# A change to a kernel

A Trainium2 kernel in raw Bass. Each change is traced through the code before it is run; then its result is given, and at the end why.

## The inputs

The reference program's inputs, by name, type and shape:

~~~text
L0_attn_x: float32 [2, 1024, 128]
L0_attn_Wg_w: float32 [128, 128]
L0_attn_Wg_b: float32 [128]
L0_attn_Wr_w: float32 [128, 128]
L0_attn_Wr_b: float32 [128]
L0_attn_Wk_w: float32 [128, 128]
L0_attn_Wk_b: float32 [128]
L0_attn_Wv_w: float32 [128, 128]
L0_attn_Wv_b: float32 [128]
L0_attn_Wo_w: float32 [128, 128]
L0_attn_Wo_b: float32 [128]
L0_attn_mg: float32 [128]
L0_attn_mr: float32 [128]
L0_attn_mk: float32 [128]
L0_attn_mv: float32 [128]
L0_attn_w: float32 [16, 8]
L0_attn_u: float32 [16, 8]
L0_ffn_Wqkv: float32 [6, 128, 3072]
L0_ffn_q_scale: float32 [6, 64]
L0_ffn_k_scale: float32 [6, 64]
L0_ffn_Wo: float32 [6, 1024, 128]
L0_ffn_ln_g: float32 [6, 128]
L0_ffn_ln_b: float32 [6, 128]
L0_ffn_W1: float32 [6, 128, 682]
L0_ffn_b1: float32 [6, 682]
L0_ffn_W2: float32 [6, 341, 128]
L0_ffn_b2: float32 [6, 128]
L0_c: float32 [2, 128]
L0_wmod: float32 [128, 768]
L1_attn_w_qkv: float32 [3072, 128]
L1_attn_w_out: float32 [128, 1024]
L1_attn_rel_bias: float32 [255, 16]
L1_ffn_gate_w: float32 [128, 8]
L1_ffn_w1: float32 [8, 128, 512]
L1_ffn_b1: float32 [8, 512]
L1_ffn_w2: float32 [8, 512, 128]
L1_ffn_b2: float32 [8, 128]
L1_c: float32 [2, 128]
L1_wmod: float32 [128, 768]
~~~

## The kernel

This version passes the check below. Parts that the changes do not touch are left out, as marked.

~~~python
from contextlib import ExitStack
import concourse.bass as bass
import concourse.mybir as mybir
F32 = mybir.dt.float32
BF16 = mybir.dt.bfloat16
F32R = mybir.dt.float32r
U32 = mybir.dt.uint32
ALU = mybir.AluOpType
ACT = mybir.ActivationFunctionType
AX = mybir.AxisListType
P = 128
B = 2
N = 1024
TOK = B * N
CH = 512
NCH = TOK // CH
PAD = 33
LAYERS = 6
HEADS = 16
HD = 64
PAIRS = HEADS // 2
WIN = 32
BLK = 128
WPB = BLK // WIN
SLOTS = TOK // BLK
INNER = HEADS * HD
FF = 341
FB = 3
FROWS = [128, 128, FF - 256]
EXPERTS = 8
EF = 512
EFB = EF // P
TB = TOK // P
LN_EPS = 1e-5
def build(nc, A, out):
    with ExitStack() as whole:
        def sb(name, shape, dt=F32, ctx=whole):
            return ctx.enter_context(nc.sbuf_tensor(name, shape, dt))
        def sem(name, ctx=whole):
            return ctx.enter_context(nc.semaphore(name))
        bank = whole.enter_context(nc.psum_tensor("bank", [P, 8, CH], F32))
# ... lines 42 to 44 left out
        ident = sb("ident", [P, P])
        mean_w = sb("mean_w", [P, P])
        eps = sb("eps", [P, 1])
        mod = sb("mod", [P, 2, 6, B])
        gate_a = sb("gate_a", [P, 2, 2, B])
        def x_chunk(c):
            return x_main[:, c // 2, (c % 2) * CH:(c % 2 + 1) * CH]
        def padded(t, c):
            return t[:, c // 2, PAD + (c % 2) * CH:PAD + (c % 2 + 1) * CH]
# ... lines 54 to 56 left out
def time_mixing_and_local(nc, A, sb, sem, bank, ident, mean_w, eps, x_main, h_in, h_mid, mod, gate_a):
    ALL = LAYERS * SLOTS
    PAIR = 2 * BLK
    CHUNKS = ALL // 2
    BLOCKS = SLOTS // 2
    WCH = 6
    WS = 10
    with ExitStack() as ctx:
        def buf(name, shape, dt=F32):
            return sb(f"lt_{name}", shape, dt, ctx=ctx)
        w_high = buf("w_high", [P, WS, CH], F32R)
        w_low = buf("w_low", [P, WS, CH], F32R)
# ... lines 69 to 78 left out
        center_w = buf("center_w", [P, P])
# ... lines 80 to 103 left out
        SV = (0, 1, 2)
        TURN = (3, 4, 5, 6)
        STAT = 7
# ... lines 107 to 113 left out
        S = type("S", (), sems)
# ... lines 115 to 120 left out
        STEPS = range(-4, ALL + 6)
        PARTS = 5
# ... lines 123 to 127 left out
        def batches(u):
            return (u,) if u < B else range(B)
        def last_flat(t, u):
            return t[:, 0:CH if u < B + 1 else PAIR]
# ... lines 132 to 142 left out
        T = type("T", (), t_sems)
# ... lines 144 to 155 left out
        stat = rows(prob[:, :, :, :, :].rearrange("p a h b k -> p (a h b k)"), NCH)
        mixed = v[:, :, :, :, :].rearrange("p r w h d -> p (r w h d)").rearrange("p (r i n) -> p r i n", r=2, i=4)
        diff, key = (rows(q_t[:, i, :, :].rearrange("p h t -> p (h t)"), 2) for i in range(2))
        acc = rows(prob_t[:, :, :, :].rearrange("p r h t -> p (r h t)"), NCH)
# ... lines 160 to 164 left out
        KEY, VALUE = (0, 0, 0, 0), (1, 1, 1, 1)
        RECEIVE, GATE = (2, 2, 0, 0), (3, 3, 1, 1)
        GROUP_MEAN, GROUP_VAR = (4, 4, 2, 2), (5, 5, 7, 7)
        OUTPUT, SECOND_VAR = (6, 6, 0, 0), (3, 3, 1, 1)
# ... lines 169 to 389 left out
                def split_low(k):
                    pool.wait_ge(S.w_high, k + 1)
                    pool.tensor_tensor(w_low[:, k % WS, :], w_raw[:, k % 2, :], w_high[:, k % WS, :].bitcast(F32),
                                       ALU.subtract).then_inc(S.w_low, 1)
# ... lines 394 to 587 left out
                def center(c):
                    pe.wait_ge(S.f_x, 32 * (c + 1))
                    if c >= 1:
                        pe.wait_ge(S.f_scaled, c)
                    pe.matmul(bank[:, STAT, 0:PAIR], center_w[:, :], f_x[:, :, :].rearrange("p b t -> p (b t)"),
                              start=True, stop=True).then_inc(S.f_mean, 1)
                def variance(c):
                    pe.wait_ge(S.f_squared, c + 1)
                    pe.matmul(bank[:, STAT, PAIR:2 * PAIR], mean_w[:, :], f_squares[:, :], start=True, stop=True)\
                      .then_inc(S.f_var, 1)
                def up(c, j):
                    r, m = c // BLOCKS % 2, FROWS[j]
                    if j == 0:
                        pe.wait_ge(S.f_normed, c + 1)
                    wait_free(pe, "up", c, j)
                    o = bank[0:m, turn_bank("up", c, j), :]
                    pe.matmul(o[:, 0:PAIR], w_1[:, r, FF + j * P:FF + j * P + m], f_norm[:, :], start=True, stop=True)
                    pe.matmul(o[:, PAIR:2 * PAIR], w_1[:, r, j * P:j * P + m], f_norm[:, :], start=True, stop=True)\
                      .then_inc(S.up, 1)
                def down(c):
                    pe.wait_ge(S.hidden, FB * (c + 1))
                    wait_free(pe, "down", c, 0)
                    for j in range(FB):
                        m = FROWS[j]
                        mm = pe.matmul(bank[:, turn_bank("down", c, 0), 0:PAIR], w_2[0:m, c // BLOCKS % 2, j, :],
                                       f_hid[0:m, j, :], start=j == 0, stop=j == FB - 1)
                    mm.then_inc(S.down, 1)
# ... lines 615 to 821 left out
                def split_high(k):
                    act.wait_ge(s_w[k % 2], 16 * (k // 2 + 1))
                    wait_place(act, k)
                    act.copy(w_high[:, k % WS, :], w_raw[:, k % 2, :]).then_inc(S.w_high, 1)
# ... lines 826 to 852 left out
                def empty_turned(g, j):
                    if g >= 2 and j == 0:
                        act.wait_ge(S.scores, g - 1)
                    act.wait_ge(S.turned, 4 * g + j + 1)
                    src = bank[:, turn_bank("turn", g, j), :].rearrange("p (h t) -> p h t", t=BLK)
                    if j < 2:
                        dst = q_t[:, g % 2, 4 * j:4 * j + 4, :]
                    else:
                        if j == 2 and has_look(g):
                            act.wait_ge(s_klook[g % 2], 16 * ((BLOCKS - 1) * (g // SLOTS) + g % SLOTS // 2))
                        elif j == 2 and g >= SLOTS:
                            act.wait_ge(S.k_cleared, 2 * (g // SLOTS - 1) + g % 2 + 1)
                        dst = k_t[:, g % 2, 4 * j - 8:4 * j - 4, WIN:WIN + BLK]
                    act.copy(dst, src).then_inc(S.turn_out, 1)
# ... lines 867 to 880 left out
                def square(c):
                    act.wait_ge(S.f_mean, c + 1)
                    act.activation(f_squares[:, :], bank[:, STAT, 0:PAIR], ACT.Square).then_inc(S.f_squared, 1)
                def inverse_dev(c):
                    act.wait_ge(S.f_var, c + 1)
                    act.activation(f_rstd[:, :], bank[:, STAT, PAIR:2 * PAIR], ACT.Ln, bias=eps[:, :]).then_inc(S.f_ln, 1)
                    act.wait_ge(S.f_ln, c + 1)
                    act.activation(f_rstd[:, :], f_rstd[:, :], ACT.Exp, scale=-0.5).then_inc(S.f_rstd, 1)
# ... lines 889 to 1159 left out
                    dve.scalar_tensor_tensor(out=f_hid[0:m, j, :], in0=bank[0:m, turn_bank("up", c, j), PAIR:2 * PAIR],
                                             scalar=lvec[0:m, c // BLOCKS % 2, 3 + j:4 + j], in1=f_gate[0:m, j, :],
                                             op0=ALU.add, op1=ALU.mult).then_inc(S.hidden, 1)
                def finish(c):
                    dve.wait_ge(S.down, c + 1)
                    if c % BLOCKS < BLOCKS - 1:
                        dve.wait_ge(s_x[(c + 1) % 2], 32 * ((c + 1) // 2 + 1))
                    dve.scalar_tensor_tensor(out=block(h_in, c),
                                             in0=bank[:, turn_bank("down", c, 0), 0:PAIR].rearrange("p (b t) -> p b t", b=B),
                                             scalar=lvec[:, c // BLOCKS % 2, 2:3], in1=block(h_mid, c),
                                             op0=ALU.add, op1=ALU.add).then_inc(S.ff_out, 1)
# ... lines 1171 to 1375 left out
def full_attention(nc, A, sb, sem, bank, ident, h_in, padded, x_chunk, mod):
    QB = N // P
    PER = B * QB
    UNITS = PAIRS * PER
    HALVES = PAIRS * B
    UPQ = 4
    QUADS = UNITS // UPQ
    QPH = QB // UPQ
    KB = N // 32
    JW = 256
    JPH = 12
    SCALE = HD ** -0.5
    with ExitStack() as ctx:
        def buf(name, shape, dt=F32):
            return sb(f"fa_{name}", shape, dt, ctx=ctx)
# ... lines 1391 to 1417 left out
        S = type("S", (), sems)
# ... lines 1419 to 1421 left out
        JOBS = ((1, 0), (1, 1), (1, 2), (1, 3), (0, 0), (0, 1), (2, 0), (2, 1), (2, 2), (2, 3), (0, 2), (0, 3))
        LOWS = [j for j in range(JPH) if JOBS[j][0] < 2]
        VALUES = [j for j in range(JPH) if JOBS[j][0] == 2]
# ... lines 1425 to 1472 left out
        STEPS = range(UNITS + 2 * UPQ)
        with nc.Block(no_gpsimd_drain=True) as block:
            @block.sync
            def _(sp):
                def load_w(p):
                    if p >= 2:
                        sp.wait_ge(S.proj, JPH * 2 * (p - 1))
                    sp.dma_start(w[:, p % 2, :, :], A["fa_w"][p]).then_inc(s_w[p % 2], 16)
                def load_w_out(p):
                    if p >= 2:
                        sp.wait_ge(S.out, 2 * UPQ * (p - 1))
                    sp.dma_start(w_out[:, p % 2, :], A["fa_wout"][p]).then_inc(s_wo[p % 2], 16)
                def load_rel(p):
                    if p >= 1:
                        sp.wait_ge(S.rel_low, p)
                    sp.dma_start(rel[:, :, :], A["fa_rel"][p]).then_inc(S.rel_in, 16)
                def place_v(half):
                    sp.wait_ge(S.v_tok, len(VALUES) * (half + 1))
                    if half >= 2:
                        sp.wait_ge(S.av, UPQ * QPH * (half - 1))
                    blocks = v[:, half % 2, :, :].rearrange("p (t i) d -> p t i d", i=UPQ)
                    for i in range(4):
                        for a in range(4):
                            exponents = 3 * (QB * half - 1) + 4 * i + a
                            if exponents > 0:
                                sp.wait_ge(S.probs, exponents)
                            sp.dma_start(blocks[32 * a:32 * a + 32, :, i, :], v_tok[32 * i:32 * i + 32, :, :])\
                              .then_inc(S.v, 16)
                load_w(0)
                sp.dma_start(anti_in[:, :], A["anti"]).then_inc(S.load, 16)
                load_rel(0)
                load_w_out(0)
                load_w(1)
                load_w_out(1)
                place_v(0)
                for half in range(1, HALVES):
                    if half % 2 == 1 and half // 2 + 2 < PAIRS:
                        load_w(half // 2 + 2)
                    place_v(half)
                    if half % 2 == 1 and half // 2 + 1 < PAIRS:
                        load_rel(half // 2 + 1)
                    if half % 2 == 0 and 2 <= half // 2 + 1 < PAIRS:
                        load_w_out(half // 2 + 1)
                sp.wait_ge(S.load, 16)
                for r in range(2):
                    sp.wait_ge(s_w[r], 16 * PAIRS // 2)
                    sp.wait_ge(s_wo[r], 16 * PAIRS // 2)
                sp.wait_ge(S.rel_in, 16 * PAIRS)
                sp.wait_ge(S.v, 256 * HALVES)
            @block.gpsimd
            def _(pool):
                def make_low(j):
                    half, i = j // JPH, j % JPH
                    kind, part = JOBS[i]
                    cols = slice(JW * part, JW * part + JW)
                    n = lows_done(half, LOWS.index(i))
                    pool.wait_ge(S.high, n + 1)
                    pool.tensor_tensor(qk_low[:, kind, half % 2, cols], raw[:, n % 4, :],
                                       qk_high[:, kind, half % 2, cols].bitcast(F32), ALU.subtract).then_inc(S.low, 1)
                def split_rel(p):
                    pool.wait_ge(S.rel_high, p + 1)
                    pool.tensor_tensor(rel_low[:, :, :], rel[:, :, :], rel_high[:, :, :].bitcast(F32), ALU.subtract)\
                        .then_inc(S.rel_low, 1)
                def widen(q):
                    pool.wait_ge(S.inv, q + 1)
                    if q >= 1:
                        pool.wait_ge(S.wide_t, q)
                    pool.tensor_copy(inv_wide[:, :, :, :], inv_sum[:, :, :].unsqueeze(3).to_broadcast([P, 2, UPQ, 32]))\
                        .then_inc(S.wide, 1)
                def divide(q):
                    pool.wait_ge(S.att, q + 1)
                    if q >= 2:
                        pool.wait_ge(S.out, 2 * (q - 1))
                    pool.tensor_tensor(att_t[:, q % 2, :].rearrange("p (u a r) -> p a u r", u=UPQ, a=4),
                                       att[:, :, :].rearrange("p a (u r) -> p a u r", u=UPQ),
                                       inv_all[:, :, :].rearrange("p a (u r) -> p a u r", u=UPQ),
                                       ALU.mult).then_inc(S.att_t, 1)
                def add(n):
                    pool.wait_ge(S.y, n + 1)
                    c = n // 2 % NCH
                    if n >= 2 * NCH:
                        pool.wait_ge(S.x, n - 2 * NCH + 1)
                    x = x_chunk(c)[:, n % 2 * JW:n % 2 * JW + JW]
                    pool.tensor_tensor(x, x, y[:, n % 2, :], ALU.add).then_inc(S.x, 1)
                pool.memset(mean_32[:, :], 1.0 / 32).then_inc(S.mean, 1)
                for i in LOWS:
                    make_low(i)
                for u in STEPS:
                    if u % UPQ == 1:
                        if weighed_at(u) is not None:
                            widen(weighed_at(u))
                        for n in outs_at(u):
                            add(n)
                    if u % UPQ == 3 and weighed_at(u) is not None:
                        divide(weighed_at(u))
                    for j in jobs_at(u):
                        if j % JPH in LOWS:
                            make_low(j)
                    if u % PER == 3 and u // PER < PAIRS:
                        split_rel(u // PER)
                pool.wait_ge(S.x, 2 * QUADS)
# ... lines 1574 to 1770 left out
            def _(dve):
                def ready_rel(p):
                    dve.wait_ge(S.rel_in, 16 * (p + 1))
                    for par in range(2):
                        dve.tensor_scalar(rel[:, par, 0:2 * P - 1], rel[:, par, 0:2 * P - 1], rel[:, par, 2 * P - 1:2 * P],
                                          None, ALU.subtract).then_inc(S.rel, 1)
                    dve.wait_ge(S.rel, 4 * p + 2)
                    for par in range(2):
                        dve.memset(rel[:, par, 2 * P - 1:2 * P], 0.0).then_inc(S.rel, 1)
                def maximum(u):
                    dve.wait_ge(S.scores, u + 1)
                    for par in range(2):
                        if u >= 2:
                            dve.wait_ge(S.probs, 3 * (u - 2) + 1 + 2 * par)
                        dve.tensor_reduce(neg_max[:, u % 2, par:par + 1],
                                          bank[:, 2 * par:2 * par + 2, :].rearrange("p a n -> p (a n)"),
                                          AX.X, ALU.max, negate=True).then_inc(S.negmax, 1)
                def turn(u):
                    q = u // UPQ
                    if u % UPQ == 0 and q >= 2:
                        dve.wait_ge(S.av, UPQ * (q - 1))
                    for par in range(2):
                        dve.wait_ge(S.probs, 3 * u + 1 + 2 * par)
                        dve.transpose(prob_t[:, q % 2, par, u % UPQ, :], prob[:, u % 2, par, :]).then_inc(S.turned, 1)
                def invert(q):
                    r = row_sum[:, q % 2, :, :]
                    dve.wait_ge(S.probs, 3 * UPQ * (q + 1))
                    dve.tensor_tensor(r[:, :, 1:2], r[:, :, 1:2], r[:, :, 2:3], ALU.add).then_inc(S.sums, 1)
                    dve.wait_ge(S.sums, q + 1)
                    if q >= 1:
                        dve.wait_ge(S.wide, q)
                    dve.reciprocal(inv_sum[:, :, :].rearrange("p a u -> p u a"), r[:, :, 0:2]).then_inc(S.inv, 1)
                def turn_inverse(q):
                    dve.wait_ge(S.wide, q + 1)
                    if q >= 1:
                        dve.wait_ge(S.inv_all, q)
                    dve.transpose(inv_t[:, :, :, :].rearrange("p a u r -> p (a u r)"),
                                  inv_wide[:, :, :, :].rearrange("p a u r -> p (a u r)")).then_inc(S.wide_t, 1)
                ready_rel(0)
                maximum(0)
                for u in STEPS:
                    s, q = u % UPQ, weighed_at(u)
                    if u + 1 < UNITS:
                        maximum(u + 1)
                    if u < UNITS:
                        turn(u)
                    if q is not None:
                        if s == 0:
                            invert(q)
                        elif s == 1:
                            turn_inverse(q)
                    if u % PER == 2 and 1 <= u // PER < PAIRS:
                        ready_rel(u // PER)
        nc.all_engine_barrier(sems_to_clear=range(min(numbers), max(numbers) + 1))
def experts(nc, A, sb, sem, bank, ident, mean_w, eps, h_in, x_main, mod, out):
    CHUNKS = EXPERTS * NCH
    with ExitStack() as ctx:
        def buf(name, shape, dt=F32):
            return sb(f"ex_{name}", shape, dt, ctx=ctx)
        center_w = buf("center_w", [P, P])
        stat = buf("stat", [P, NCH, CH])
        gate_w = buf("gate_w", [P, EXPERTS])
        b2_rows = buf("b2_rows", [EXPERTS, P])
        b2 = buf("b2", [P, EXPERTS])
        iota = buf("iota", [P, EXPERTS])
        logits = buf("logits", [P, TB, EXPERTS])
# ... lines 1837 to 1839 left out
        pick = buf("pick", [P, 2, TB, EXPERTS])
        wt = buf("wt", [P, 4, TB])
        cw = buf("cw", [P, TB, EXPERTS])
        cw_t = buf("cw_t", [EXPERTS, TOK])
        cw_all = buf("cw_all", [P, 2, NCH, CH])
        cw_kept = nc.dram_tensor("cw_kept", (EXPERTS, TOK), F32, kind="Internal").ap()
        w1 = buf("w1", [P, 2, EF])
        w1_high = buf("w1_high", [P, 2, EF], F32R)
        w1_low = buf("w1_low", [P, 2, EF], F32R)
        w2 = buf("w2", [P, 2, EFB, P])
        w2_high = buf("w2_high", [P, 2, EFB, P], F32R)
        w2_low = buf("w2_low", [P, 2, EFB, P], F32R)
# ... lines 1852 to 1856 left out
        hid_low = buf("hid_low", [P, 2, EFB, CH], F32R)
        part = buf("part", [P, CH])
        acc = buf("acc", [P, NCH, CH])
        y = buf("y", [P, NCH, 4, P])
        names = ("center mean squared var ln rstd scaled h gate b2 b2_turned b2_out iota w1_even w1_odd w2_even w2_odd b1_even b1_odd h_high h_low w_high w_low logits logits_out top index "
                 "index_f diff exp wt pick cw cw_turned cw_t cw_kept cw_even cw_odd up gelu high_even high_odd hid_low down part added done turned "
                 "y out").split()
        S = type("S", (), {n: sem(f"s_ex_{n}") for n in names})
        s_w1 = (S.w1_even, S.w1_odd)
        s_w2 = (S.w2_even, S.w2_odd)
        s_b1 = (S.b1_even, S.b1_odd)
        s_cw = (S.cw_even, S.cw_odd)
        UP, DOWN = (0, 1, 2, 3), (4, 5)
        def h_chunk(c):
            return h_in[:, c // 2, PAD + (c % 2) * CH:PAD + (c % 2) * CH + CH]
        def x_chunk(c):
            return x_main[:, c // 2, (c % 2) * CH:(c % 2) * CH + CH]
        with nc.Block(no_gpsimd_drain=True) as block:
            @block.sync
            def _(sp):
                def load_expert(e):
                    r = e % 2
                    if e >= 2:
                        sp.wait_ge(S.w_low, 2 * (e - 1))
                        sp.wait_ge(S.gelu, EFB * NCH * (e - 1))
                    sp.dma_start(w1[:, r, :], A["ex_w1"][e]).then_inc(s_w1[r], 16)
                    sp.dma_start(b1[:, r, :], A["ex_b1"][e]).then_inc(s_b1[r], 16)
                    sp.dma_start(w2[:, r, :, :], A["ex_w2"][e]).then_inc(s_w2[r], 16)
                def spread_weights(e):
                    if e >= 2:
                        sp.wait_ge(S.part, NCH * (e - 1))
                    sp.dma_start(cw_all[:, e % 2, :, :].rearrange("p c n -> p (c n)"),
                                 cw_kept[e:e + 1, :].to_broadcast([P, TOK])).then_inc(s_cw[e % 2], 16)
                sp.dma_start(gate_w[:, :], A["gate_w"]).then_inc(S.gate, 16)
                load_expert(0)
                sp.dma_start(iota[:, :], A["iota"]).then_inc(S.iota, 16)
                sp.dma_start(b2_rows[:, :], A["ex_b2"]).then_inc(S.b2, 16)
                load_expert(1)
                sp.wait_ge(S.cw_t, NCH)
                sp.dma_start(cw_kept, cw_t[:, :]).then_inc(S.cw_kept, 16)
                sp.wait_ge(S.cw_kept, 16)
                spread_weights(0)
                spread_weights(1)
                for e in range(2, EXPERTS):
                    load_expert(e)
                    spread_weights(e)
                rows = out.rearrange("b (t p) d -> p (b t) d", p=P)
                for c in range(NCH):
                    sp.wait_ge(S.y, c + 1)
                    sp.dma_start(rows[:, 4 * c:4 * c + 4, :], y[:, c, :, :]).then_inc(S.out, 16)
                for r in range(2):
                    for s in (s_w1, s_w2, s_b1, s_cw):
                        sp.wait_ge(s[r], 16 * EXPERTS // 2)
                for s in (S.gate, S.b2, S.iota):
                    sp.wait_ge(s, 16)
                sp.wait_ge(S.out, 16 * NCH)
            @block.gpsimd
            def _(pool):
                def split_low(e):
                    r = e % 2
                    pool.wait_ge(S.w_high, 2 * e + 1)
                    pool.tensor_tensor(w1_low[:, r, :], w1[:, r, :], w1_high[:, r, :].bitcast(F32), ALU.subtract)\
                        .then_inc(S.w_low, 1)
                    pool.wait_ge(S.w_high, 2 * e + 2)
                    pool.tensor_tensor(w2_low[:, r, :, :], w2[:, r, :, :], w2_high[:, r, :, :].bitcast(F32), ALU.subtract)\
                        .then_inc(S.w_low, 1)
                split_low(0)
                split_low(1)
                for e in range(2, EXPERTS):
                    split_low(e)
            @block.tensor
            def _(pe):
                def up(n):
                    e, c = n // NCH, n % NCH
                    if c == 0:
                        pe.wait_ge(S.w_low, 2 * e + 1)
                    if e == 0:
                        pe.wait_ge(S.h_low, c + 1)
                    if n == 0:
                        pe.wait_ge(S.scaled, NCH)
                    for j in range(EFB):
                        if n >= 1:
                            pe.wait_ge(S.gelu, EFB * (n - 1) + j + 1)
                        o, col = bank[:, UP[j], :], slice(j * P, (j + 1) * P)
                        pe.matmul(o, w1_high[:, e % 2, col], h_high[:, c, :], start=True, stop=False)
                        pe.matmul(o, w1_high[:, e % 2, col], h_low[:, c, :], start=False, stop=False)
                        pe.matmul(o, w1_low[:, e % 2, col], h_high[:, c, :], start=False, stop=True).then_inc(S.up, 1)
                def down(n):
                    e = n // NCH
                    if n % NCH == 0:
                        pe.wait_ge(S.w_low, 2 * e + 2)
                    if n >= 2:
                        pe.wait_ge(S.part, n - 1)
                    o = bank[:, DOWN[n % 2], :]
                    for j in range(EFB):
                        pe.wait_ge((S.high_even, S.high_odd)[j % 2], EFB // 2 * n + j // 2 + 1)
                        pe.matmul(o, w2_high[:, e % 2, j, :], hid_high[:, n % 2, j, :], start=j == 0, stop=False)
                        pe.matmul(o, w2_low[:, e % 2, j, :], hid_high[:, n % 2, j, :], start=False, stop=False)
                        pe.wait_ge(S.hid_low, EFB * n + j + 1)
                        mm = pe.matmul(o, w2_high[:, e % 2, j, :], hid_low[:, n % 2, j, :], start=False, stop=j == EFB - 1)
                    mm.then_inc(S.down, 1)
                def turn_weights():
                    pe.wait_ge(S.cw, 1)
                    pe.wait_ge(S.b2_out, 1)
                    for c in range(NCH):
                        if c >= 2:
                            pe.wait_ge(S.cw_t, c - 1)
                        for i in range(4):
                            mm = pe.transpose(bank[0:EXPERTS, 6 + c % 2, i * P:(i + 1) * P], cw[:, 4 * c + i, :], ident[:, :])
                        mm.then_inc(S.cw_turned, 1)
                def turn_out(c):
                    pe.wait_ge(S.done, c + 1)
                    if c >= 2:
                        pe.wait_ge(S.y, c - 1)
                    for i in range(4):
                        mm = pe.transpose(bank[:, 6 + c % 2, i * P:(i + 1) * P], acc[:, c, i * P:(i + 1) * P], ident[:, :])
                    mm.then_inc(S.turned, 1)
                pe.wait_ge(S.center, 1)
                for c in range(NCH):
                    pe.matmul(bank[:, c, :], center_w[:, :], x_chunk(c), start=True, stop=True).then_inc(S.mean, 1)
                for c in range(NCH):
                    pe.wait_ge(S.squared, c + 1)
                    if c >= 2:
                        pe.wait_ge(S.ln, c - 1)
                    pe.matmul(bank[:, 4 + c % 2, :], mean_w[:, :], stat[:, c, :], start=True, stop=True).then_inc(S.var, 1)
                pe.wait_ge(S.gate, 16)
                for t in range(TB):
                    if t % 4 == 0:
                        pe.wait_ge(S.h, t // 4 + 1)
                    mm = pe.matmul(bank[:, 6, t * EXPERTS:(t + 1) * EXPERTS], h_chunk(t // 4)[:, t % 4 * P:t % 4 * P + P],
                                   gate_w[:, :], start=True, stop=True)
                mm.then_inc(S.logits, 1)
                pe.wait_ge(S.b2, 16)
                pe.transpose(bank[:, 7, 0:EXPERTS], b2_rows[:, :], ident[0:EXPERTS, 0:EXPERTS])\
                  .then_inc(S.b2_turned, 1)
                up(0)
                for n in range(CHUNKS):
                    if n + 1 < CHUNKS:
                        up(n + 1)
                    if n == 0:
                        turn_weights()
                    down(n)
                    if n == CHUNKS - 1:
                        for c in range(NCH):
                            turn_out(c)
            @block.scalar
            def _(act):
                def split_high(e):
                    r = e % 2
                    act.wait_ge(s_w1[r], 16 * (e // 2 + 1))
                    if e >= 2:
                        act.wait_ge(S.up, EFB * NCH * (e - 1))
                    act.copy(w1_high[:, r, :], w1[:, r, :]).then_inc(S.w_high, 1)
                    act.wait_ge(s_w2[r], 16 * (e // 2 + 1))
                    if e >= 2:
                        act.wait_ge(S.down, NCH * (e - 1))
                    act.copy(w2_high[:, r, :, :], w2[:, r, :, :]).then_inc(S.w_high, 1)
                def gelu(n):
                    e, c = n // NCH, n % NCH
                    if c == 0:
                        act.wait_ge(s_b1[e % 2], 16 * (e // 2 + 1))
                    for j in range(EFB):
                        act.wait_ge(S.up, EFB * n + j + 1)
                        if n >= 2:
                            act.wait_ge(S.hid_low, EFB * (n - 2) + j + 1)
                        act.activation(hid[:, n % 2, j, :], bank[:, UP[j], :], ACT.Gelu, bias=b1[:, e % 2, j:j + 1])\
                           .then_inc(S.gelu, 1)
                        if j % 2 == 0:
                            act.wait_ge(S.gelu, EFB * n + j + 1)
                            if n >= 2:
                                act.wait_ge(S.down, n - 1)
                            act.copy(hid_high[:, n % 2, j, :], hid[:, n % 2, j, :]).then_inc(S.high_even, 1)
                def empty_turned(c):
                    act.wait_ge(S.turned, c + 1)
                    act.copy(y[:, c, :, :].rearrange("p t d -> p (t d)"), bank[:, 6 + c % 2, :]).then_inc(S.y, 1)
                act.preload_act_table_set("natural_log_exp_and_others")
                for c in range(NCH):
                    act.wait_ge(S.mean, c + 1)
                    act.activation(stat[:, c, :], bank[:, c, :], ACT.Square).then_inc(S.squared, 1)
                for c in range(NCH):
                    act.wait_ge(S.var, c + 1)
                    act.activation(stat[:, c, :], bank[:, 4 + c % 2, :], ACT.Ln, bias=eps[:, :]).then_inc(S.ln, 1)
                    act.wait_ge(S.ln, c + 1)
                    act.activation(stat[:, c, :], stat[:, c, :], ACT.Exp, scale=-0.5).then_inc(S.rstd, 1)
                split_high(0)
                for c in range(NCH):
                    act.wait_ge(S.h, c + 1)
                    act.copy(h_high[:, c, :], h_chunk(c)).then_inc(S.h_high, 1)
                act.wait_ge(S.diff, 1)
                act.activation(wt[:, 1, :], wt[:, 0, :], ACT.Exp).then_inc(S.exp, 1)
                for n in range(CHUNKS):
                    gelu(n)
                    if n == 1:
                        for c in range(NCH):
                            act.wait_ge(S.cw_turned, c + 1)
                            act.copy(cw_t[:, c * CH:(c + 1) * CH], bank[0:EXPERTS, 6 + c % 2, :]).then_inc(S.cw_t, 1)
                        split_high(1)
                    elif n % NCH == 1 and n // NCH + 1 < EXPERTS:
                        split_high(n // NCH + 1)
                for c in range(NCH):
                    empty_turned(c)
            @block.vector
            def _(dve):
                def route():
                    dve.wait_ge(S.logits, 1)
                    dve.tensor_copy(logits[:, :, :].rearrange("p t e -> p (t e)"), bank[:, 6, 0:TB * EXPERTS])\
                       .then_inc(S.logits_out, 1)
                    dve.wait_ge(S.b2_turned, 1)
                    dve.tensor_copy(b2[:, :], bank[:, 7, 0:EXPERTS]).then_inc(S.b2_out, 1)
                    dve.wait_ge(S.logits_out, 1)
                    for t in range(TB):
                        dve.max(top[:, t, :], logits[:, t, :]).then_inc(S.top, 1)
                    dve.wait_ge(S.top, TB)
                    dve.tensor_tensor(wt[:, 0, :], top[:, :, 1], top[:, :, 0], ALU.subtract).then_inc(S.diff, 1)
                    for t in range(TB):
                        dve.max_index(top_i[:, t, :], top[:, t, :], logits[:, t, :]).then_inc(S.index, 1)
                    dve.wait_ge(S.index, TB)
                    dve.tensor_copy(top_f[:, :, :], top_i[:, :, :]).then_inc(S.index_f, 1)
                    dve.wait_ge(S.exp, 1)
                    dve.tensor_scalar(wt[:, 2, :], wt[:, 1, :], 1.0, None, ALU.add).then_inc(S.wt, 1)
                    dve.wait_ge(S.wt, 1)
                    dve.reciprocal(wt[:, 2, :], wt[:, 2, :]).then_inc(S.wt, 1)
                    dve.wait_ge(S.wt, 2)
                    dve.tensor_tensor(wt[:, 3, :], wt[:, 1, :], wt[:, 2, :], ALU.mult).then_inc(S.wt, 1)
                    dve.wait_ge(S.index_f, 1)
                    dve.wait_ge(S.iota, 16)
                    for k in range(2):
                        dve.tensor_tensor(pick[:, k, :, :], top_f[:, :, k:k + 1].to_broadcast([P, TB, EXPERTS]),
                                          iota[:, :].unsqueeze(1).to_broadcast([P, TB, EXPERTS]), ALU.is_equal)\
                           .then_inc(S.pick, 1)
                    dve.wait_ge(S.wt, 3)
                    dve.wait_ge(S.pick, 2)
                    for k in range(2):
                        dve.tensor_tensor(pick[:, k, :, :], pick[:, k, :, :],
                                          wt[:, 2 + k, :].unsqueeze(2).to_broadcast([P, TB, EXPERTS]), ALU.mult)\
                           .then_inc(S.pick, 1)
                    dve.wait_ge(S.pick, 4)
                    dve.tensor_tensor(cw[:, :, :], pick[:, 0, :, :], pick[:, 1, :, :], ALU.add).then_inc(S.cw, 1)
                def split_hidden(n):
                    for j in range(EFB):
                        if n >= 2 and j == 0:
                            dve.wait_ge(S.down, n - 1)
                        if j % 2 == 0:
                            dve.wait_ge(S.high_even, EFB // 2 * n + j // 2 + 1)
                        else:
                            dve.wait_ge(S.gelu, EFB * n + j + 1)
                            dve.tensor_copy(hid_high[:, n % 2, j, :], hid[:, n % 2, j, :]).then_inc(S.high_odd, 1)
                            dve.wait_ge(S.high_odd, EFB // 2 * n + j // 2 + 1)
                        dve.tensor_tensor(hid_low[:, n % 2, j, :], hid[:, n % 2, j, :], hid_high[:, n % 2, j, :].bitcast(F32),
                                          ALU.subtract).then_inc(S.hid_low, 1)
                def weigh(n):
                    e, c = n // NCH, n % NCH
                    if c == 0:
                        dve.wait_ge(s_cw[e % 2], 16 * (e // 2 + 1))
                    if n == 0:
                        dve.wait_ge(S.b2_out, 1)
                    if n > NCH:
                        dve.wait_ge(S.added, n - NCH)
                    dve.wait_ge(S.down, n + 1)
                    dve.scalar_tensor_tensor(out=acc[:, c, :] if e == 0 else part[:, :], in0=bank[:, DOWN[n % 2], :],
                                             scalar=b2[:, e:e + 1], in1=cw_all[:, e % 2, c, :], op0=ALU.add, op1=ALU.mult)\
                       .then_inc(S.part, 1)
                    if e > 0:
                        dve.wait_ge(S.part, n + 1)
                        dve.tensor_tensor(acc[:, c, :], acc[:, c, :], part[:, :], ALU.add).then_inc(S.added, 1)
                def finish(c):
                    dve.wait_ge(S.added, CHUNKS - 2 * NCH + c + 1)
                    dve.scalar_tensor_tensor(out=acc[:, c, :], in0=acc[:, c, :], scalar=mod[:, 1, 5, c // 2:c // 2 + 1],
                                             in1=x_chunk(c), op0=ALU.mult, op1=ALU.add).then_inc(S.done, 1)
                dve.tensor_tensor(center_w[:, :], ident[:, :], mean_w[:, :], ALU.subtract).then_inc(S.center, 1)
                for c in range(NCH):
                    b = c // 2
                    dve.wait_ge(S.rstd, c + 1)
                    dve.scalar_tensor_tensor(out=stat[:, c, :], in0=bank[:, c, :], scalar=mod[:, 1, 4, b:b + 1],
                                             in1=stat[:, c, :], op0=ALU.mult, op1=ALU.mult).then_inc(S.scaled, 1)
                    dve.wait_ge(S.scaled, c + 1)
                    dve.tensor_scalar(h_chunk(c), stat[:, c, :], mod[:, 1, 3, b:b + 1], None, ALU.add).then_inc(S.h, 1)
                for c in range(NCH):
                    dve.wait_ge(S.h_high, c + 1)
                    dve.tensor_tensor(h_low[:, c, :], h_chunk(c), h_high[:, c, :].bitcast(F32), ALU.subtract).then_inc(S.h_low, 1)
                route()
                split_hidden(0)
                for n in range(CHUNKS):
                    if n + 1 < CHUNKS:
                        split_hidden(n + 1)
                    weigh(n)
                for c in range(NCH):
                    finish(c)
def _constants():
    import numpy as np
    f = np.float32
# ... lines 2148 to 2153 left out
    scale = np.power(base[None, :], power[:, None]).astype(f)
# ... lines 2155 to 2159 left out
    def blocks(a):
        return np.ascontiguousarray(a.reshape(N // P, P, 2 * HD).transpose(1, 0, 2))
# ... lines 2162 to 2168 left out
    return {
# ... lines 2170 to 2172 left out
        "iota": np.tile(np.arange(EXPERTS, dtype=f), (P, 1)),
    }
def _layout(d):
    import numpy as np
    c = np.ascontiguousarray
    def cat(*a):
        return c(np.stack(a, 1))
    def again(a):
        return c(np.concatenate([a, a[-1:]], 0))
    L = d
# ... lines 2183 to 2187 left out
    w2 = np.zeros((LAYERS, P, FB, P), np.float32)
# ... lines 2189 to 2216 left out
def kernel(**inputs):
# ... lines 2218 to 2224 left out
    for name, a in host.items():
        arrays[f"in_{name}_dram"] = _np.ascontiguousarray(a)
        aps[name] = nc.dram_tensor(f"in_{name}_dram", a.shape, _mybir.dt.from_np(a.dtype), kind="ExternalInput").ap()
    o = nc.dram_tensor("out_0_dram", (B, N, P), F32, kind="ExternalOutput").ap()
# ... lines 2229 to 2232 left out
~~~

## The check

Each version is built for the chip and then run in the instruction-level simulator with its race detector on. The run must end, and the outputs must be finite and agree with the reference within bounds. A version can fail by a data race, a semaphore race, a deadlock, NaN or inf, wrong values, a read of memory that it has not written, or a refusal by the build. The simulator fills memory that was never written with NaN and refuses most reads of bytes that still belong to an earlier tile.

## Change 1, to the kernel above

~~~diff
--- before.py
+++ after.py
@@ -1859,7 +1859,7 @@
         acc = buf("acc", [P, NCH, CH])
         y = buf("y", [P, NCH, 4, P])
         names = ("center mean squared var ln rstd scaled h gate b2 b2_turned b2_out iota w1_even w1_odd w2_even w2_odd b1_even b1_odd h_high h_low w_high w_low logits logits_out top index "
-                 "index_f diff exp wt pick cw cw_turned cw_t cw_kept cw_even cw_odd up gelu high_even high_odd hid_low down part added done turned "
+                 "index_f diff exp wt pick cw cw_turned cw_t cw_kept cw_even cw_odd up gelu high_even high_odd hid_low down part added last done turned "
                  "y out").split()
         S = type("S", (), {n: sem(f"s_ex_{n}") for n in names})
         s_w1 = (S.w1_even, S.w1_odd)
@@ -1867,6 +1867,7 @@
         s_b1 = (S.b1_even, S.b1_odd)
         s_cw = (S.cw_even, S.cw_odd)
         UP, DOWN = (0, 1, 2, 3), (4, 5)
+        CENTER, VAR = (4, 5, 6, 7), (0, 1, 2, 3)
         def h_chunk(c):
             return h_in[:, c // 2, PAD + (c % 2) * CH:PAD + (c % 2) * CH + CH]
         def x_chunk(c):
@@ -1901,15 +1902,19 @@
                     load_expert(e)
                     spread_weights(e)
                 rows = out.rearrange("b (t p) d -> p (b t) d", p=P)
-                for c in range(NCH):
+                for c in range(NCH - 1):
                     sp.wait_ge(S.y, c + 1)
                     sp.dma_start(rows[:, 4 * c:4 * c + 4, :], y[:, c, :, :]).then_inc(S.out, 16)
+                c = NCH - 1
+                for i in range(2):
+                    sp.wait_ge(S.y, NCH + i)
+                    sp.dma_start(rows[:, 4 * c + 2 * i:4 * c + 2 * i + 2, :], y[:, c, 2 * i:2 * i + 2, :]).then_inc(S.out, 16)
                 for r in range(2):
                     for s in (s_w1, s_w2, s_b1, s_cw):
                         sp.wait_ge(s[r], 16 * EXPERTS // 2)
                 for s in (S.gate, S.b2, S.iota):
                     sp.wait_ge(s, 16)
-                sp.wait_ge(S.out, 16 * NCH)
+                sp.wait_ge(S.out, 16 * (NCH + 1))
             @block.gpsimd
             def _(pool):
                 def split_low(e):
@@ -1920,23 +1925,30 @@
                     pool.wait_ge(S.w_high, 2 * e + 2)
                     pool.tensor_tensor(w2_low[:, r, :, :], w2[:, r, :, :], w2_high[:, r, :, :].bitcast(F32), ALU.subtract)\
                         .then_inc(S.w_low, 1)
-                split_low(0)
-                split_low(1)
-                for e in range(2, EXPERTS):
+                pool.wait_ge(s_w1[0], 16)
+                pool.tensor_copy(w1_high[:, 0, :], w1[:, 0, :]).then_inc(S.w_high, 1)
+                pool.wait_ge(S.w_high, 1)
+                pool.tensor_tensor(w1_low[:, 0, :], w1[:, 0, :], w1_high[:, 0, :].bitcast(F32), ALU.subtract).then_inc(S.w_low, 1)
+                pool.wait_ge(s_w2[0], 16)
+                pool.tensor_copy(w2_high[:, 0, :, :], w2[:, 0, :, :]).then_inc(S.w_high, 1)
+                pool.wait_ge(S.w_high, 2)
+                pool.tensor_tensor(w2_low[:, 0, :, :], w2[:, 0, :, :], w2_high[:, 0, :, :].bitcast(F32), ALU.subtract)\
+                    .then_inc(S.w_low, 1)
+                for e in range(1, EXPERTS):
                     split_low(e)
             @block.tensor
             def _(pe):
-                def up(n):
+                def up(n, js=range(EFB)):
                     e, c = n // NCH, n % NCH
                     if c == 0:
                         pe.wait_ge(S.w_low, 2 * e + 1)
                     if e == 0:
                         pe.wait_ge(S.h_low, c + 1)
-                    if n == 0:
-                        pe.wait_ge(S.scaled, NCH)
-                    for j in range(EFB):
+                    for j in js:
                         if n >= 1:
                             pe.wait_ge(S.gelu, EFB * (n - 1) + j + 1)
+                        else:
+                            pe.wait_ge(S.ln, j + 1)
                         o, col = bank[:, UP[j], :], slice(j * P, (j + 1) * P)
                         pe.matmul(o, w1_high[:, e % 2, col], h_high[:, c, :], start=True, stop=False)
                         pe.matmul(o, w1_high[:, e % 2, col], h_low[:, c, :], start=False, stop=False)
@@ -1947,6 +1959,10 @@
                         pe.wait_ge(S.w_low, 2 * e + 2)
                     if n >= 2:
                         pe.wait_ge(S.part, n - 1)
+                    elif n == 0:
+                        pe.wait_ge(S.logits_out, 1)
+                    else:
+                        pe.wait_ge(S.b2_out, 1)
                     o = bank[:, DOWN[n % 2], :]
                     for j in range(EFB):
                         pe.wait_ge((S.high_even, S.high_odd)[j % 2], EFB // 2 * n + j // 2 + 1)
@@ -1957,7 +1973,7 @@
                     mm.then_inc(S.down, 1)
                 def turn_weights():
                     pe.wait_ge(S.cw, 1)
-                    pe.wait_ge(S.b2_out, 1)
+                    pe.wait_ge(S.scaled, NCH)
                     for c in range(NCH):
                         if c >= 2:
                             pe.wait_ge(S.cw_t, c - 1)
@@ -1969,36 +1985,47 @@
                     if c >= 2:
                         pe.wait_ge(S.y, c - 1)
                     for i in range(4):
+                        if c == NCH - 1 and i == 2:
+                            pe.wait_ge(S.done, NCH + 1)
                         mm = pe.transpose(bank[:, 6 + c % 2, i * P:(i + 1) * P], acc[:, c, i * P:(i + 1) * P], ident[:, :])
-                    mm.then_inc(S.turned, 1)
+                        if i == 3 or c == NCH - 1 and i == 1:
+                            mm.then_inc(S.turned, 1)
+                def center(c):
+                    pe.matmul(bank[:, CENTER[c], :], center_w[:, :], x_chunk(c), start=True, stop=True).then_inc(S.mean, 1)
+                def variance(c):
+                    pe.wait_ge(S.squared, c + 1)
+                    pe.matmul(bank[:, VAR[c], :], mean_w[:, :], stat[:, c, :], start=True, stop=True).then_inc(S.var, 1)
+                def gate_logits(c):
+                    pe.wait_ge(S.h, c + 1)
+                    for t in range(4 * c, 4 * c + 4):
+                        mm = pe.matmul(bank[:, 4, t * EXPERTS:(t + 1) * EXPERTS], h_chunk(c)[:, t % 4 * P:t % 4 * P + P],
+                                       gate_w[:, :], start=True, stop=True)
+                    mm.then_inc(S.logits, 1)
                 pe.wait_ge(S.center, 1)
+                center(0)
+                center(1)
+                variance(0)
+                center(2)
+                variance(1)
+                center(3)
+                variance(2)
+                variance(3)
+                pe.wait_ge(S.gate, 16)
                 for c in range(NCH):
-                    pe.matmul(bank[:, c, :], center_w[:, :], x_chunk(c), start=True, stop=True).then_inc(S.mean, 1)
-                for c in range(NCH):
-                    pe.wait_ge(S.squared, c + 1)
-                    if c >= 2:
-                        pe.wait_ge(S.ln, c - 1)
-                    pe.matmul(bank[:, 4 + c % 2, :], mean_w[:, :], stat[:, c, :], start=True, stop=True).then_inc(S.var, 1)
-                pe.wait_ge(S.gate, 16)
-                for t in range(TB):
-                    if t % 4 == 0:
-                        pe.wait_ge(S.h, t // 4 + 1)
-                    mm = pe.matmul(bank[:, 6, t * EXPERTS:(t + 1) * EXPERTS], h_chunk(t // 4)[:, t % 4 * P:t % 4 * P + P],
-                                   gate_w[:, :], start=True, stop=True)
-                mm.then_inc(S.logits, 1)
+                    gate_logits(c)
+                    up(0, (c,))
                 pe.wait_ge(S.b2, 16)
-                pe.transpose(bank[:, 7, 0:EXPERTS], b2_rows[:, :], ident[0:EXPERTS, 0:EXPERTS])\
+                pe.transpose(bank[:, 5, 0:EXPERTS], b2_rows[:, :], ident[0:EXPERTS, 0:EXPERTS])\
                   .then_inc(S.b2_turned, 1)
-                up(0)
                 for n in range(CHUNKS):
                     if n + 1 < CHUNKS:
                         up(n + 1)
                     if n == 0:
                         turn_weights()
                     down(n)
-                    if n == CHUNKS - 1:
-                        for c in range(NCH):
-                            turn_out(c)
+                    if n > CHUNKS - NCH:
+                        turn_out(n - (CHUNKS - NCH) - 1)
+                turn_out(NCH - 1)
             @block.scalar
             def _(act):
                 def split_high(e):
@@ -2027,21 +2054,38 @@
                                 act.wait_ge(S.down, n - 1)
                             act.copy(hid_high[:, n % 2, j, :], hid[:, n % 2, j, :]).then_inc(S.high_even, 1)
                 def empty_turned(c):
-                    act.wait_ge(S.turned, c + 1)
-                    act.copy(y[:, c, :, :].rearrange("p t d -> p (t d)"), bank[:, 6 + c % 2, :]).then_inc(S.y, 1)
+                    if c < NCH - 1:
+                        act.wait_ge(S.turned, c + 1)
+                        act.copy(y[:, c, :, :].rearrange("p t d -> p (t d)"), bank[:, 6 + c % 2, :]).then_inc(S.y, 1)
+                        return
+                    for i in range(2):
+                        act.wait_ge(S.turned, c + 1 + i)
+                        act.copy(y[:, c, 2 * i:2 * i + 2, :].rearrange("p t d -> p (t d)"),
+                                 bank[:, 6 + c % 2, 2 * i * P:2 * i * P + 2 * P]).then_inc(S.y, 1)
                 act.preload_act_table_set("natural_log_exp_and_others")
-                for c in range(NCH):
+                def square(c):
                     act.wait_ge(S.mean, c + 1)
-                    act.activation(stat[:, c, :], bank[:, c, :], ACT.Square).then_inc(S.squared, 1)
-                for c in range(NCH):
+                    act.activation(stat[:, c, :], bank[:, CENTER[c], :], ACT.Square).then_inc(S.squared, 1)
+                def inverse_dev(c):
                     act.wait_ge(S.var, c + 1)
-                    act.activation(stat[:, c, :], bank[:, 4 + c % 2, :], ACT.Ln, bias=eps[:, :]).then_inc(S.ln, 1)
+                    act.activation(stat[:, c, :], bank[:, VAR[c], :], ACT.Ln, bias=eps[:, :]).then_inc(S.ln, 1)
                     act.wait_ge(S.ln, c + 1)
                     act.activation(stat[:, c, :], stat[:, c, :], ACT.Exp, scale=-0.5).then_inc(S.rstd, 1)
-                split_high(0)
-                for c in range(NCH):
+                def round_tokens(c):
                     act.wait_ge(S.h, c + 1)
                     act.copy(h_high[:, c, :], h_chunk(c)).then_inc(S.h_high, 1)
+                square(0)
+                square(1)
+                inverse_dev(0)
+                square(2)
+                inverse_dev(1)
+                square(3)
+                round_tokens(0)
+                inverse_dev(2)
+                round_tokens(1)
+                inverse_dev(3)
+                round_tokens(2)
+                round_tokens(3)
                 act.wait_ge(S.diff, 1)
                 act.activation(wt[:, 1, :], wt[:, 0, :], ACT.Exp).then_inc(S.exp, 1)
                 for n in range(CHUNKS):
@@ -2058,11 +2102,11 @@
             @block.vector
             def _(dve):
                 def route():
-                    dve.wait_ge(S.logits, 1)
-                    dve.tensor_copy(logits[:, :, :].rearrange("p t e -> p (t e)"), bank[:, 6, 0:TB * EXPERTS])\
+                    dve.wait_ge(S.logits, NCH)
+                    dve.tensor_copy(logits[:, :, :].rearrange("p t e -> p (t e)"), bank[:, 4, 0:TB * EXPERTS])\
                        .then_inc(S.logits_out, 1)
                     dve.wait_ge(S.b2_turned, 1)
-                    dve.tensor_copy(b2[:, :], bank[:, 7, 0:EXPERTS]).then_inc(S.b2_out, 1)
+                    dve.tensor_copy(b2[:, :], bank[:, 5, 0:EXPERTS]).then_inc(S.b2_out, 1)
                     dve.wait_ge(S.logits_out, 1)
                     for t in range(TB):
                         dve.max(top[:, t, :], logits[:, t, :]).then_inc(S.top, 1)
@@ -2123,25 +2167,55 @@
                     dve.wait_ge(S.added, CHUNKS - 2 * NCH + c + 1)
                     dve.scalar_tensor_tensor(out=acc[:, c, :], in0=acc[:, c, :], scalar=mod[:, 1, 5, c // 2:c // 2 + 1],
                                              in1=x_chunk(c), op0=ALU.mult, op1=ALU.add).then_inc(S.done, 1)
+                def finish_ahead(c):
+                    g = mod[:, 1, 5, c // 2:c // 2 + 1]
+                    dve.wait_ge(S.added, CHUNKS - 2 * NCH)
+                    dve.scalar_tensor_tensor(out=acc[:, c, :], in0=acc[:, c, :], scalar=g, in1=x_chunk(c), op0=ALU.mult,
+                                             op1=ALU.add).then_inc(S.last, 1)
+                    dve.tensor_scalar(cw_all[:, 1, c, :], cw_all[:, 1, c, :], g, None, ALU.mult).then_inc(S.last, 1)
+                def weigh_last(c):
+                    e, n = EXPERTS - 1, CHUNKS - 1
+                    dve.wait_ge(S.added, n - NCH)
+                    dve.wait_ge(S.last, 2)
+                    dve.wait_ge(S.down, n + 1)
+                    for i in range(2):
+                        o = slice(2 * P * i, 2 * P * i + 2 * P)
+                        dve.scalar_tensor_tensor(out=part[:, o], in0=bank[:, DOWN[n % 2], o], scalar=b2[:, e:e + 1],
+                                                 in1=cw_all[:, 1, c, o], op0=ALU.add, op1=ALU.mult).then_inc(S.part, 1)
+                        dve.wait_ge(S.part, n + 1 + i)
+                        dve.tensor_tensor(acc[:, c, o], acc[:, c, o], part[:, o], ALU.add).then_inc(S.done, 1)
                 dve.tensor_tensor(center_w[:, :], ident[:, :], mean_w[:, :], ALU.subtract).then_inc(S.center, 1)
-                for c in range(NCH):
+                def scale(c):
                     b = c // 2
                     dve.wait_ge(S.rstd, c + 1)
-                    dve.scalar_tensor_tensor(out=stat[:, c, :], in0=bank[:, c, :], scalar=mod[:, 1, 4, b:b + 1],
+                    dve.scalar_tensor_tensor(out=stat[:, c, :], in0=bank[:, CENTER[c], :], scalar=mod[:, 1, 4, b:b + 1],
                                              in1=stat[:, c, :], op0=ALU.mult, op1=ALU.mult).then_inc(S.scaled, 1)
                     dve.wait_ge(S.scaled, c + 1)
                     dve.tensor_scalar(h_chunk(c), stat[:, c, :], mod[:, 1, 3, b:b + 1], None, ALU.add).then_inc(S.h, 1)
-                for c in range(NCH):
+                def split_tokens(c):
                     dve.wait_ge(S.h_high, c + 1)
                     dve.tensor_tensor(h_low[:, c, :], h_chunk(c), h_high[:, c, :].bitcast(F32), ALU.subtract).then_inc(S.h_low, 1)
+                scale(0)
+                scale(1)
+                split_tokens(0)
+                scale(2)
+                split_tokens(1)
+                scale(3)
+                split_tokens(2)
+                split_tokens(3)
                 route()
                 split_hidden(0)
                 for n in range(CHUNKS):
                     if n + 1 < CHUNKS:
                         split_hidden(n + 1)
-                    weigh(n)
-                for c in range(NCH):
-                    finish(c)
+                    if n < CHUNKS - 1:
+                        weigh(n)
+                    else:
+                        weigh_last(NCH - 1)
+                    if CHUNKS - NCH <= n < CHUNKS - 1:
+                        finish(n - (CHUNKS - NCH))
+                    if n == CHUNKS - NCH:
+                        finish_ahead(NCH - 1)
 def _constants():
     import numpy as np
     f = np.float32
~~~

### Trace

1. The hunks, in order.
- The semaphore list gains `last`.
- `CENTER=(4,5,6,7)` and `VAR=(0,1,2,3)` are new PSUM banks for the layer norm.
- The SP queue stores the last chunk in two halves, waiting `S.y` 4 and 5; the final `S.out` wait becomes 16*5.
- On gpsimd, expert 0's high parts are now copied by pool, which increments `S.w_high` twice; `split_low` starts at e=1.
- On PE, `up` takes `js` and waits `S.ln` for n=0. `down` gains waits for n=0 and n=1. `turn_weights` waits `S.scaled`. `turn_out(3)` increments `S.turned` twice. Centre and variance are interleaved, and gate logits alternate with `up(0, (c,))`, with logits in bank 4 and b2 in bank 5.
- On ACT, `split_high(0)` is gone, the norm is reordered, and `empty_turned(3)` is in halves.
- On DVE, `route` reads banks 4 and 5, `finish_ahead` and `weigh_last` are new, and the loops are reordered.

2. Norm order: can it deadlock? PE issues center0, center1, variance0 (squared 1), center2, variance1, center3, variance2, variance3. ACT issues square0, square1, inverse0 (var 1), square2 (mean 3), inverse1 (var 2), square3 (mean 4), round0 (h 1), inverse2, round1 (h 2), inverse3, round2, round3. DVE issues scale0 (rstd 1), scale1 (rstd 2), split0 (h_high 1), scale2 (rstd 3), split1, scale3, split2, split3. Each wait names something issued earlier in its producer's stream, with no circle: h 1 needs rstd 1 only, and center3 stands ahead of variance2.

3. Are the early banks free when reused? `up(0,(j,))` writes bank j, last read by the Ln of chunk j, and `pe.wait_ge(S.ln, j + 1)` covers that. Logits go to bank 4 after `S.h` 1, which follows `scaled` 1, the last read of CENTER[0]. The b2 transpose in bank 5 follows `S.h` 4. `turn_weights` on banks 6 and 7 waits `S.scaled` 4. `down(0)` on bank 4 waits `S.logits_out` 1, and `down(1)` on bank 5 waits `S.b2_out` 1. All are ordered.

4. Logit counts: four increments, and `dve.wait_ge(S.logits, NCH)` waits for 4. Every logit matmul has `start=True, stop=True` and disjoint 8-column outputs, so the written bits cleared across the bank do no harm, as nothing accumulates there.

5. Pool's new copies: `w1`, `w2` and the F32R high tensors are in SBUF, so gpsimd may reach them. The copies wait `s_w1[0]` 16 and `s_w2[0]` 16. `load_expert(2)` waits `S.w_low` 2, so expert 0's raw weights are read before they are overwritten. ACT's `split_high(2)` waits `S.up` 16 and `S.down` 4 before writing slot 0. The data side holds.

6. Who increments `S.w_high`? Before, ACT alone did, in queue order. Now pool makes two increments for e=0 and ACT makes those from e=1. Pool relies on `pool.wait_ge(S.w_high, 2)` to see its own `w2_high` copy complete. Can ACT's first increment, from `split_high(1)`, come before pool's second?
 ACT reaches `split_high(1)` at n==1, after gelu(0), gelu(1) and `cw_turned` 4, then waits `s_w1[1]` 16.
 gelu(0) and gelu(1) wait `S.up` 1..8. PE's `up(0)` waits `S.w_low` 1; `up(1)` has c=1 and no weight wait. Thus pool's first copy and first subtraction precede ACT's increment.
 `turn_weights` waits `S.cw`, `S.scaled` and `S.cw_t`. `S.cw` comes from DVE's `route`, which uses logits, b2, iota and exp, nothing from pool.
 The only PE wait on `S.w_low` 2 is in `down(0)`, issued after `turn_weights`. gelu(0) and gelu(1) skip the `S.down` and `S.hid_low` waits, which need n>=2. `load_expert(1)` has no wait at all.

7. So nothing orders pool's `w2_high[0]` increment against ACT's `w1_high[1]` increment. If the DMA of w2[0] is late, the count can reach 2 by pool's first plus ACT's first. Pool's wait for 2 then passes with its own copy unfinished. The Trainium skill's GPSIMD Engine Reference says consecutive Pool instructions are no barrier between the cores and that a semaphore wait is needed; here the wait can be met by the wrong increment. Another engine's step is not ordered by timing alone. The original kept separate counters where two engines produce, `high_even` and `high_odd`. In a typical run pool's copies end early, so values would likely be right, yet the semaphore hazard stands.

8. Last chunk arithmetic on DVE: at n=28, `finish_ahead(3)` waits `S.added` 24; acc[3] was last updated at n=27, whose add is number 24. It forms acc*g+x and scales `cw_all[:,1,3,:]`, loaded for expert 7 and already waited for by weigh(28). weigh(29) and weigh(30) read chunks 1 and 2 only. `weigh_last` waits added 27, which matches adds for n=4..30, then last 2 and down 32. `S.part` stands at 31, so waits for 32 and 33 are right. The formula is algebraically equal. `S.done` is 3 from `finish(0..2)`, then 4 and 5.

9. `turn_out(3)` uses bank 7. Transposes i=0,1 follow done 4 and raise turned to 4; ACT then reads columns 0..255. PE then waits done 5 only and writes columns 256..511 of the same bank. Is there a wait on `S.y` between them? `pe.wait_ge(S.y, c - 1)` asks only for 2, and `done` comes from DVE. Columns are disjoint, but bank and quadrants are the same, and the PSUM page says an engine read beside a TensorE write there collides whatever the columns. This is a second, later hazard, at the very end, unordered.

10. Stores: `S.y` reaches 5, the halves cover rows 12..13 and 14..15, and five DMAs give 80. The count closes.

11. Weighing: values, counts and deadlock look sound. Two orders are missing: the two-engine count of `S.w_high` (steps 6 and 7), met early in the experts phase, and the bank 7 overlap (step 9), met in the last microseconds. The first is met first, so a semaphore race is the forecast, with the bank conflict behind it.

Verdict before the run: it fails with a semaphore race (chance of passing: 21 in 100).

### Result

The version failed with a semaphore race.

~~~text
SemaphoreRace: Activation (I-52759) increments semaphore 200:s_ex_w_high from 2 to 3 and is not ordered after Pool (I-51368)'s wait for it >= 2, which can be met by Pool (I-51366) (incremented it to 2) and also by this update: on hardware the wait may pass after either.
~~~

## Trying a fix

Steps 6 and 7 found it: Activation's 2 to 3 is `split_high(1)`'s first increment, unordered after Pool's wait for 2. Here it can be made to follow that wait; `S.w_low` 2 proves it passed, keeping counts. Step 9's bank 7 overlap also needs `S.y` 4 before the second transposes.

~~~diff
--- before.py
+++ after.py
@@ -1988,4 +1988,5 @@
                         if c == NCH - 1 and i == 2:
                             pe.wait_ge(S.done, NCH + 1)
+                            pe.wait_ge(S.y, NCH)
                         mm = pe.transpose(bank[:, 6 + c % 2, i * P:(i + 1) * P], acc[:, c, i * P:(i + 1) * P], ident[:, :])
                         if i == 3 or c == NCH - 1 and i == 1:
@@ -2031,4 +2032,6 @@
                 def split_high(e):
                     r = e % 2
+                    if e == 1:
+                        act.wait_ge(S.w_low, 2)
                     act.wait_ge(s_w1[r], 16 * (e // 2 + 1))
                     if e >= 2:
~~~

Pool raises `S.w_low` to 2 only after its wait for `S.w_high` 2, so every Activation increment now follows that wait. Pool's expert 0 work needs only its two loads, so no circle forms. The `S.y` 4 wait needs only the first half's copy, which follows `S.turned` 4, already issued. No count changes. The remaining risk is a second fault hidden in the reordered norm or the last chunk, whose counts balance. Chance of passing: 88 in 100.

The patched version passed the check.

The pass confirms that `act.wait_ge(S.w_low, 2)` closes the reported race, though the patched version was not run on a chip. It cures the fault and keeps Pool's copies, but holds Activation until Pool's second subtraction ends; a separate semaphore for those copies would avoid that. `pe.wait_ge(S.y, NCH)` gives up overlap between the first half's copy and the second transposes, and no run tested it alone.

## Why change 1 failed

The deciding rule: an increment that a `>=` wait did not count is safe when it is ordered after the wait, or after the increments that the wait counted. Here it was ordered after neither.

In the passing kernel Activation alone made every `S.w_high` increment, in queue order, so no other engine could fill the count.

Harm on a chip is unclear. The wait can pass early, but copy and subtraction cover the same partitions, so each Q7 core reads what it wrote itself. The GPSIMD page's warning is about partitions that a different core wrote.

The trace in hindsight. The forecast was right; steps 6 and 7 decided it.

Step 6 is false in "nothing from pool": `S.logits` 4 comes after `up(0, (0,))`, which waits `S.w_low` 1. The missing order against Pool's second copy remains.

Step 7 is right that the wait can be met by the wrong increment, but it gives the barrier warning without its condition: that rule concerns partitions a different core wrote, and these two instructions share their core map.

Step 9's bank 7 overlap was not reported. The patched version removes it with the wait for `S.y` 4. Whether the check would have reported it is not shown, as no run had the first fault cured and this overlap left in.

No step rested on left-out lines.

To carry over. When part of a job moves to a second engine but keeps the old semaphore, check for each wait on it whether the other engine's increment can fill the count first; follow the waits back until an order is found or missing.
